# A change to a kernel

A Trainium2 kernel in raw Bass. Each change is traced through the code before it is run; then its result is given, and at the end why.

## The inputs

The reference program's inputs, by name, type and shape:

~~~text
L0_attn_hidden_states: float32 [2, 512, 512]
L0_attn_in_proj_w: float32 [18560, 512]
L0_attn_conv_w: float32 [10240, 1, 4]
L0_attn_conv_b: float32 [10240]
L0_attn_dt_bias: float32 [128]
L0_attn_A_log: float32 [128]
L0_attn_D: float32 [128]
L0_attn_norm_weight: float32 [8192]
L0_attn_out_proj_w: float32 [512, 8192]
L0_ffn_W: float32 [512, 512]
L0_ffn_b: float32 [512]
L0_ffn_A: float32 [64, 512]
L0_ffn_B: float32 [512, 64]
L0_ffn_gate_w: float32 [4, 512]
L0_ffn_gate_b: float32 [4]
~~~

## The kernel

This version passes the check below. Parts that the changes do not touch are left out, as marked.

~~~python
from contextlib import ExitStack
import numpy as np
import concourse.bass as bass
from concourse import mybir
F32 = mybir.dt.float32
F32R = mybir.dt.float32r
ALU = mybir.AluOpType
ACT = mybir.ActivationFunctionType
AXX = mybir.AxisListType.X
P = 128
NB, L, HID = 2, 512, 512
HEADS, HD, STATE, GROUPS, TAPS = 128, 64, 128, 8, 4
INTER = HEADS * HD
GN = GROUPS * STATE
KT = HID // P
NJ = L // P
NS = NJ - 1
STEPS = INTER // P
PER_GROUP = STEPS // GROUPS
EPS = 1e-5
RANKS = (8, 16, 32, 64)
MAXR = RANKS[-1]
NR = len(RANKS)
AG = MAXR + NR
UNITS = 2 * GROUPS + STEPS
LOADS = 1 + GROUPS + STEPS
NPAR = 7
SERIES = (1.0, 0.33333333660263703, 0.1999985316596525, 0.14296178997116357, 0.10853287901120869, 0.11612164608329507)
TOP = len(SERIES) - 1
ACT_XT = NJ
(ACT_ABS, ACT_DE, ACT_AGT, ACT_AGC, ACT_EX, ACT_UT, ACT_E, ACT_DEC, ACT_TAB, ACT_TABD) = range(ACT_XT + 1, ACT_XT + 11)
PRO_ACT = ACT_TABD
(POOL_RSTD, POOL_RSTD2, POOL_ACC), PRO_POOL = range(1, 4), 3
PE_XT = NJ
(PE_DT, PE_AG, PE_AGT, PE_FFN, PE_UT, PE_LORA, PE_CS, PE_TABD) = range(PE_XT + 1, PE_XT + 9)
PRO_PE = PE_TABD
PRO_DVE_VAR1 = NJ + 1
PRO_DVE_VAR = 2 * PRO_DVE_VAR1
PRO_DVE_XN = PRO_DVE_VAR + NJ
PRO_DVE_XT = PRO_DVE_XN + NJ
PRO_DVE_LOG = PRO_DVE_XT + 4 + TOP + 1
PRO_DVE_SC = PRO_DVE_LOG + 4
PRO_DVE_UM = PRO_DVE_SC + 16
PRO_DVE_LORA = PRO_DVE_UM + NJ
PRO_DVE_CS = PRO_DVE_LORA + 3
PRO_DVE_DTT = PRO_DVE_CS + 1
PRO_DVE = PRO_DVE_DTT + 1
DVE_BLOCKS = 1
ACT_BLOCKS = NJ - DVE_BLOCKS
CONST, SCALED, WARM = 6, 3, 12
CR = 4
def mixer_kernel(nc, x, w_step, w_bc, w_dtag, w_out, par, headpar, w_ffn, w_b, b_ffn, b_gate, out):
    with ExitStack() as ctx:
        def sb(name, shape, dt=F32):
            return ctx.enter_context(nc.sbuf_tensor(name, shape, dt))
        def sem(name):
            return ctx.enter_context(nc.semaphore(name))
        cs_dram = nc.dram_tensor("cs_rows", [NB, HEADS, L], F32, kind="Internal").ap()
        ec_dram = nc.dram_tensor("ec_rows", [NB, HEADS, L], F32, kind="Internal").ap()
# ... lines 60 to 70 left out
        xTh = sb("xTh", [P, NB, KT, L], F32R)
        xTl = sb("xTl", [P, NB, KT, L], F32R)
        gt = sb("gt", [P, GROUPS, L])
# ... lines 74 to 79 left out
        acc = sb("acc", [P, NB, NJ, HID])
        raw = sb("raw", [P, 2, 2 * KT * P])
        wh = sb("wh", [P, 2, 2 * KT * P], F32R)
        wl = sb("wl", [P, 2, 2 * KT * P], F32R)
# ... lines 84 to 88 left out
        mt = sb("mt", [P, 2, 2, L])
        cv = sb("cv", [P, 2, L])
        h2 = sb("h2", [P, 2, L])
        xt = sb("xt", [P, NJ, P])
        xd = sb("xd", [P, NS, P])
        S = sb("S", [P, NS, P])
        yo = sb("yo", [P, NS * P])
        tg = sb("tg", [P, L])
        sg = sb("sg", [P, 2, L])
# ... lines 98 to 103 left out
        rr = sb("rr", [P, NJ])
        part = sb("part", [P, ACT_BLOCKS, HID])
# ... lines 106 to 132 left out
        dec, dtd = yo[:, :], S[:, :, :].rearrange("p c k -> p (c k)")
        def bank(name):
            return ctx.enter_context(nc.psum_tensor(name, [P, L], F32))
        bo = [bank(f"bo{j}") for j in range(NJ)]
        bh, bg, bt, by = bank("bh"), bank("bg"), bank("bt"), bank("by")
        bank_b, bank_c, bank_t, bank_s = (bh, bt), (bg, by), (bh, bg), (bh, bt)
        v_bc = sem("v_bc")
        ld_hp, ld_par, ld_wb, const_ok, scaled = (sem(n) for n in ("ld_hp", "ld_par", "ld_wb", "const_ok", "scaled"))
        ld_x, ld_ffn = [[sem(f"ld_x{i}_{h}") for h in range(2)] for i in range(NB)], sem("ld_ffn")
        ld_raw = [sem(f"ld_raw{i}") for i in range(2)]
        ld_rawo = [sem(f"ld_rawo{i}") for i in range(2)]
        ld_cs = [sem(f"ld_cs{i}") for i in range(2)]
        ld_ec = [sem(f"ld_ec{i}") for i in range(2)]
        st_cs, st_out = sem("st_cs"), sem("st_out")
        a_dr, p_acc, t_fin, v_xl = sem("a_dr"), sem("p_acc"), sem("t_fin"), sem("v_xl")
        pv, pa, pp, pe_ = sem("pro_dve"), sem("pro_act"), sem("pro_pool"), sem("pro_pe")
        a_ffn, p_ffn = sem("a_ffn"), sem("p_ffn")
        a_tap, a_th, a_tg, a_rl, a_ex, a_s1, a_xh, a_sq, a_wh, a_wn, a_woh, a_bt = (sem(n) for n in (
            "a_tap", "a_th", "a_tg", "a_rl", "a_ex", "a_s1", "a_xh", "a_sq", "a_wh", "a_wn", "a_woh", "a_bt"))
        p_wl, p_wol, p_xl, p_sqa, p_rr = (sem(n) for n in ("p_wl", "p_wol", "p_xl", "p_sqa", "p_rr"))
        v_tap, v_h2, v_x, v_xd, v_m, v_s, v_y1, v_off, v_add, v_xg, v_sg, v_g, v_ms, v_acc = (sem(n) for n in (
            "v_tap", "v_h2", "v_x", "v_xd", "v_m", "v_s", "v_y1", "v_off", "v_add", "v_xg", "v_sg", "v_g", "v_ms",
            "v_acc"))
        t_b, t_c, t_gm, t_bt, t_hs, t_g, t_t, t_st, t_d, t_off, t_out, t_ss = (sem(n) for n in (
            "t_b", "t_c", "t_gm", "t_bt", "t_hs", "t_g", "t_t", "t_st", "t_d", "t_off", "t_out", "t_ss"))
        def did(n, per=1, k=None):
            return n * per + (CR + (per if k is None else k))
        def landed(n):
            return 16 * (n // 2 + 1)
        def squares(b, m):
            return CR + (b * STEPS + m + 1) - (b * STEPS + m) // PER_GROUP - 1
        def start(eng, sems):
            for s in sems:
                eng.sem_inc(s, CR)
        def has(m):
            return 0 <= m < STEPS
        def bank_y(b, m):
            return bh if b + 1 == NB and m == STEPS - 1 else by
        def bc_unit(b, g, u):
            return 2 * (b * GROUPS + g) + u
        def conv_bc(g, u):
            return cv[:, u, :] if g % 2 == 0 else (sq, sqa)[u]
        def dtag(b):
            return b * LOADS
        def bc(b, g):
            return b * LOADS + 1 + g
        def step(b, m):
            return b * LOADS + 1 + GROUPS + m
        def width(n):
            return KT * (P + AG) if n % LOADS == 0 else 2 * KT * P
        def chunk(c):
            return slice(P * c, P * (c + 1))
        def bank_x(b, j):
            return bo[j] if b == 0 else bank_t[j % 2]
        block = ctx.enter_context(nc.Block())
        @block.sync
        def _(sp):
            def load_x(b):
                for h, half in enumerate((slice(0, 2), slice(2, 4))):
                    sp.dma_start(acc[:, b, half], x[b].rearrange("(j p) d -> p j d", p=P)[:, half, :]) \
                        .then_inc(ld_x[b][h], 16)
            def load_par():
                sp.dma_start(par_sb[:, :, :], par).then_inc(ld_par, 16)
                sp.dma_start(bg_row[:, :], b_gate.unsqueeze(0).broadcast_to([P, NR])).then_inc(ld_par, 16)
            def load_wb():
                for h in range(2):
                    sp.dma_start(w_b_sb[MAXR * h:MAXR * (h + 1), :], w_b).then_inc(ld_wb, 16)
                sp.dma_start(b_row[:, :], b_ffn.unsqueeze(0).broadcast_to([P, HID])).then_inc(ld_wb, 16)
            def load(n):
                r = n % LOADS
                src = w_dtag if r == 0 else w_bc[r - 1] if r <= GROUPS else w_step[r - 1 - GROUPS]
                sp.wait_ge(p_wl, did(n - 2))
                sp.dma_start(raw[:, n % 2, 0:width(n)], src).then_inc(ld_raw[n % 2], 16)
            def store(b):
                last = b * GROUPS + (GROUPS - 1)
                blocks = out[b].rearrange("(j p) d -> p j d", p=P)
                if b + 1 < NB:
                    sp.wait_ge(v_acc, did(last, DVE_BLOCKS))
                    sp.wait_ge(p_acc, did(last, ACT_BLOCKS))
                    sp.dma_start(blocks, acc[:, b, :, :]).then_inc(st_out, 16)
                else:
                    for j in range(NJ):
                        sp.wait_ge(v_acc, did(last, DVE_BLOCKS, j + 1))
                        sp.dma_start(blocks[:, j, :], acc[:, b, j, :]).then_inc(st_out, 16)
            load_x(0)
            sp.dma_start(hp[:, :], headpar).then_inc(ld_hp, 16)
            load(dtag(0))
            load(bc(0, 0))
            for b in range(NB):
                sp.wait_ge(a_ex, did(b * STEPS - 1))
                sp.dma_start(raw_f, w_ffn).then_inc(ld_ffn, 16)
                if b == 0:
                    load_par()
# ... lines 226 to 260 left out
        def _(act):
# ... lines 262 to 264 left out
            def split_hi(n):
                act.wait_ge(ld_raw[n % 2], landed(n))
                act.activation(wh[:, n % 2, 0:width(n)], raw[:, n % 2, 0:width(n)], ACT.Copy).then_inc(a_wh, 1)
            def last_tap(un, u, src):
                act.wait_ge(v_h2, did(un - 2))
                act.activation(cv[:, u, :], src[:, :], ACT.Identity, bias=par_sb[:, un % UNITS, TAPS:TAPS + 1],
                               scale=par_sb[:, un % UNITS, TAPS - 1:TAPS]).then_inc(a_tap, 1)
            def tanh_conv(n, u, dst):
                act.wait_ge(v_tap, did(n, 3))
                act.activation(dst[:, :], cv[:, u, :], ACT.Tanh, scale=0.5).then_inc(a_th, 1)
            def first_tap(b, g, u, src):
                un = b * UNITS + 2 * g + u
                if g != 1:
                    act.wait_ge(v_h2, did(un - 2 if g == 0 else un - 4))
                elif u == 0:
                    act.wait_ge(p_sqa, squares(b - 1, STEPS - 1))
                else:
                    act.wait_ge(t_ss, did(b * GROUPS - 1))
                act.activation(conv_bc(g, u)[:, :], src[:, :], ACT.Identity, bias=par_sb[:, un % UNITS, TAPS:TAPS + 1],
                               scale=par_sb[:, un % UNITS, TAPS - 1:TAPS]).then_inc(a_tap, 1)
            def tanh_bc(b, g, u, dst):
                act.wait_ge(v_bc, did(bc_unit(b, g, u), 3))
                act.activation(dst[:, :], conv_bc(g, u)[:, :], ACT.Tanh, scale=0.5).then_inc(a_th, 1)
            def rises(b, m, h):
                for j in range(NJ):
                    e = act.activation(mt[:, m % 2, h, chunk(j)], cs_row[:, m % 2, h, chunk(j)], ACT.Relu,
                                       bias=cs_tok[:, j, 2 * m + h:2 * m + h + 1], scale=-1.0)
                e.then_inc(a_rl, 1)
            def token_hi(b, j):
                act.wait_ge(pe_, b * PRO_PE + j + 1)
                act.activation(xTh[:, b, :, chunk(j)], bank_x(b, j)[:, :].rearrange("p (k t) -> p k t", k=KT),
                               ACT.Copy).then_inc(pa, 1)
            def split_ffn(b):
                act.wait_ge(ld_ffn, 16 * b + 16)
                act.wait_ge(t_g, did(b * STEPS - 1))
                act.activation(whf[b], raw_f, ACT.Copy).then_inc(a_ffn, 1)
            def dt_parts(b):
                act.wait_ge(pe_, b * PRO_PE + PE_DT)
                act.activation(dm, bh[:, :], ACT.Relu, bias=hp[:, 0:1])
                act.activation(dab, bh[:, :], ACT.Abs, bias=hp[:, 0:1]).then_inc(pa, 1)
                act.wait_ge(pa, b * PRO_ACT + ACT_ABS)
                act.activation(de, dab, ACT.Exp, scale=-1.0).then_inc(pa, 1)
            def drain(g):
                act.wait_ge(p_rr, did(g))
                act.wait_ge(t_out, did(g * PER_GROUP + (PER_GROUP - 1)))
                act.wait_ge(p_acc, did(g - 1, ACT_BLOCKS))
                for j in range(DVE_BLOCKS, NJ):
                    act.activation(part[:, j - DVE_BLOCKS, :], bo[j][:, :], ACT.Identity, scale=rr[:, j:j + 1]) \
                        .then_inc(a_dr, 1)
            def take_b(b, g):
                act.wait_ge(t_bt, did(b * GROUPS + g))
                act.activation(btok[:, g], bo[3][:, 0:NS * P].rearrange("p (c k) -> p c k", c=NS),
                               ACT.Copy).then_inc(a_bt, 1)
            for b in range(NB):
# ... lines 319 to 330 left out
                if b > 0:
                    drain(b * GROUPS - 1)
                act.wait_ge(pv, b * PRO_DVE + PRO_DVE_SC)
                act.activation(ex[:, :, :], sc[:, :, :], ACT.Exp).then_inc(pa, 1)
                for g in range(GROUPS):
                    act.wait_ge(t_b, did(b * GROUPS + g))
# ... lines 337 to 342 left out
                    first_tap(b, g, 1, bank_c[g % 2])
                    split_hi(bc(b, g + 2))
                    if g == 0:
                        act.wait_ge(pe_, b * PRO_PE + PE_UT)
                        act.activation(uT, by[:, :], ACT.Copy).then_inc(pa, 1)
                    tanh_bc(b, g, 0, bank_b[g % 2])
                    if g == 2:
                        act.wait_ge(pv, b * PRO_DVE + PRO_DVE_CS)
                        act.activation(ecT, csT, ACT.Exp).then_inc(pa, 1)
                        for c in range(NS):
                            e = act.activation(dec[:, chunk(c)], csT[:, chunk(c)], ACT.Exp, scale=-1.0,
                                               bias=csT[:, P * c + P - 1:P * c + P])
                        e.then_inc(pa, 1)
                    if g == 4:
                        act.wait_ge(pe_, b * PRO_PE + PE_CS)
                        act.activation(cs_tok[:, :, :], bo[0][:, :].rearrange("p (j h) -> p j h", j=NJ), ACT.Copy)
                        act.activation(dt_tok[:, :, :], bo[1][:, :].rearrange("p (j h) -> p j h", j=NJ), ACT.Copy) \
                            .then_inc(pa, 1)
                    if g == 5:
                        act.wait_ge(pe_, b * PRO_PE + PE_TABD)
                        act.activation(dd_tok[:, :, :], bo[0][:, 0:NS * P].rearrange("p (j h) -> p j h", j=NS), ACT.Copy)
                        act.activation(cd_bc[:, :, :], bo[1][:, 0:(NS - 1) * P].rearrange("p (j h) -> p j h", j=NS - 1),
                                       ACT.Copy).then_inc(pa, 1)
                tanh_bc(b, GROUPS - 1, 1, bank_c[(GROUPS - 1) % 2])
                take_b(b, GROUPS - 3)
                for m in range(-2, STEPS + 2):
# ... lines 369 to 375 left out
                    def weights_and_state():
                        act.wait_ge(ld_rawo[1 - u], landed(n - 1))
                        act.activation(raw_o[:, 1 - u, :], raw_o[:, 1 - u, :], ACT.Identity,
                                       scale=par_sb[:, 2 * GROUPS + m - 1, 6:7]).then_inc(a_wn, 1)
                        act.wait_ge(a_wn, did(n - 1))
                        act.wait_ge(t_out, did(n - 3))
                        act.activation(woh[:, 1 - u, :], raw_o[:, 1 - u, :], ACT.Copy).then_inc(a_woh, 1)
                        act.wait_ge(t_st, did(n - 1))
                        act.wait_ge(t_off, did(n - 2))
                        act.activation(S[:, 0, :], other[:, 0:P], ACT.Copy).then_inc(a_s1, 1)
# ... lines 386 to 407 left out
                            act.wait_ge(p_sqa, squares(b, m - 3))
                            act.activation(sq[:, :], xg[:, u, :], ACT.Square).then_inc(a_sq, 1)
                    if has(m):
                        act.wait_ge(ld_cs[u], landed(n))
                        act.wait_ge(t_d, did(n - 2))
                        rises(b, m, 0)
                        act.wait_ge(t_g, did(n))
                        act.wait_ge(v_sg, did(n - 1))
                        act.activation(tg[:, :], bg[:, :], ACT.Tanh, scale=0.5).then_inc(a_tg, 1)
                        tanh_conv(n, u, mine)
                        if m == 0:
                            take_b(b, GROUPS - 1)
                    if has(m - 1) and not ahead:
                        weights_and_state()
                    if m == STEPS and b + 1 < NB:
                        split_ffn(b + 1)
                    if has(m):
                        rises(b, m, 1)
                        act.wait_ge(a_rl, did(n, 2))
                        act.activation(mt[:, u], mt[:, u], ACT.Exp, scale=-1.0).then_inc(a_ex, 1)
                    if has(m) and (has(m + 2) or b + 1 < NB):
                        act.wait_ge(t_g, did(n))
                        split_hi(step(b, m + 2))
        @block.gpsimd
        def _(pool):
            start(pool, (p_acc, p_wl, p_wol, p_xl, p_sqa, p_rr))
            pool.memset(ident[:, :], 0.0).then_inc(const_ok, 1)
            pool.memset(causal[:, :], 0.25).then_inc(const_ok, 1)
            pool.memset(ones[:, :], 1.0).then_inc(const_ok, 1)
            pool.memset(minus_half[:, :], -0.5).then_inc(const_ok, 1)
# ... lines 438 to 444 left out
            def scale_consts():
                pool.wait_ge(scaled, 1)
                pool.wait_ge(ld_par, 32)
                pool.tensor_scalar(nA[:, 1:2], nA[:, 0:1], -1.0, 1.0, ALU.mult, ALU.mult).then_inc(scaled, 1)
                pool.tensor_scalar(par_sb[:, :, 5:6], par_sb[:, :, 5:6], 0.5, 1.0, ALU.mult, ALU.mult) \
                    .then_inc(scaled, 1)
            def pieces(cols):
                return [slice(c, min(c + 256, cols)) for c in range(0, cols, 256)]
            def split_lo(n):
                pool.wait_ge(a_wh, did(n))
                for cols in pieces(width(n)):
                    e = pool.tensor_tensor(wl[:, n % 2, cols], raw[:, n % 2, cols], wh[:, n % 2, cols].bitcast(F32),
                                           ALU.subtract)
                e.then_inc(p_wl, 1)
            def rms(g):
                pool.wait_ge(v_ms, did(g))
                pool.tensor_tensor(rr[:, :], ms[:, :], minus_half[:, :], ALU.pow).then_inc(p_rr, 1)
            def split_ffn_lo(b, h):
                pool.wait_ge(a_ffn, b + 1)
                for cols in pieces(KT * HID)[4 * h:4 * h + 4]:
                    e = pool.tensor_tensor(wlf[b][:, cols], raw_f[:, cols], whf[b][:, cols].bitcast(F32), ALU.subtract)
                if h == 1:
                    e.then_inc(p_ffn, 1)
            def add_drained(b, g, blocks):
                if g % GROUPS == 0:
                    pool.wait_ge(pp, b * PRO_POOL + POOL_ACC)
                for i in blocks:
                    j = DVE_BLOCKS + i
                    pool.wait_ge(a_dr, did(g, ACT_BLOCKS, i + 1))
                    for cols in pieces(HID):
                        e = pool.tensor_tensor(acc[:, b, j, cols], acc[:, b, j, cols], part[:, i, cols], ALU.add)
                    e.then_inc(p_acc, 1)
            def add_bias(b, j):
                if j == 0:
                    pool.wait_ge(ld_wb, 48)
                    pool.wait_ge(pv, b * PRO_DVE + PRO_DVE_LORA)
                for cols in pieces(HID):
                    e = pool.tensor_tensor(acc[:, b, j, cols], acc[:, b, j, cols], b_row[:, cols], ALU.add)
                if j == NJ - 1:
                    e.then_inc(pp, 1)
            def inverse_dev(b):
                for h in range(2):
                    pool.wait_ge(pv, b * PRO_DVE + PRO_DVE_VAR1 * (h + 1))
                    pool.tensor_tensor(rstd[:, 2 * h:2 * h + 2], ve[:, 2 * h:2 * h + 2], minus_half[:, 0:2], ALU.pow) \
                        .then_inc(pp, 1)
            for b in range(NB):
# ... lines 491 to 501 left out
                if b > 0:
                    add_drained(b - 1, b * GROUPS - 1, range(ACT_BLOCKS))
                for g in range(2, GROUPS):
                    split_lo(bc(b, g))
                for m in range(-2, STEPS + 2):
                    n, u = b * STEPS + m, m % 2
                    if m == STEPS - 4 and b + 1 < NB:
                        inverse_dev(b + 1)
                    if m == STEPS + 1 and b + 1 < NB:
                        split_ffn_lo(b + 1, 0)
                    if has(m - 2) and (b + 1 < NB or has(m - 1)):
                        pool.wait_ge(a_xh, did(n - 2))
                        for cols in pieces(L):
# ... lines 515 to 534 left out
                        add_drained(b, (n - 2) // PER_GROUP - 1, range(ACT_BLOCKS - 1))
                    if has(m - 2) and m > 3 and (m - 3) % PER_GROUP == 0:
                        add_drained(b, (n - 3) // PER_GROUP - 1, (ACT_BLOCKS - 1,))
                    if 2 <= m < 2 + NJ:
                        add_bias(b, m - 2)
            rms(NB * GROUPS - 1)
        @block.tensor
        def _(pe):
            start(pe, (t_b, t_c, t_gm, t_bt, t_hs, t_g, t_t, t_st, t_d, t_off, t_out, t_ss))
            pe.wait_ge(const_ok, CONST)
            for i in range(WARM):
                pe.matmul(by[:, chunk(i % NJ)], ident[:, :], ident[:, :], start=True, stop=True)
            def three(dst, lhs, rhs, stop=True):
                pairs = [(lhs[a], rhs[c]) for a, c in ((0, 0), (0, 1), (1, 0))]
                for n, (a, c) in enumerate(pairs):
                    for k in range(KT):
                        mm = pe.matmul(dst, a(k), c(k), start=(n == 0 and k == 0),
                                       stop=(stop and n == 2 and k == KT - 1))
                return mm
            def weights(w, u, kind):
                return lambda k: w[:, u, (kind * KT + k) * P:(kind * KT + k + 1) * P]
            def tokens(t, b, j=None):
                return lambda k: t[:, b, k, :] if j is None else t[:, b, k, chunk(j)]
            def project(dst, b, u, kind):
                return three(dst[:, :], (weights(wh, u, kind), weights(wl, u, kind)), (tokens(xTh, b), tokens(xTl, b)))
            def turn_tokens(b, j):
                pe.wait_ge(pv, b * PRO_DVE + (PRO_DVE_VAR + j + 1 if b == 0 or j < 2 else PRO_DVE_XN + j - 1))
                for k in range(KT):
                    mm = pe.transpose(bank_x(b, j)[:, chunk(k)], xn[:, j, chunk(k)], ident[:, :])
                mm.then_inc(pe_, 1)
            def project_dt(b):
                pe.wait_ge(p_wl, did(dtag(b)))
                pe.wait_ge(pv, b * PRO_DVE + PRO_DVE_XT)
                three(bh[:, :], tuple((lambda k, w=w: w[:, dtag(b) % 2, chunk(k)]) for w in (wh, wl)),
                      (tokens(xTh, b), tokens(xTl, b))).then_inc(pe_, 1)
            def project_ag(b):
                cols = lambda k: slice(KT * P + AG * k, KT * P + AG * (k + 1))
                three(bg[0:AG, :], tuple((lambda k, w=w: w[:, dtag(b) % 2, cols(k)]) for w in (wh, wl)),
                      (tokens(xTh, b), tokens(xTl, b))).then_inc(pe_, 1)
            def turn_ag(b):
                pe.wait_ge(pa, b * PRO_ACT + ACT_AGT)
                pe.wait_ge(v_xg, did(b * STEPS - 1))
                for j in range(NJ):
                    mm = pe.transpose(by[:, AG * j:AG * (j + 1)], agT[:, chunk(j)], ident[0:AG, 0:AG])
                mm.then_inc(pe_, 1)
            def project_ffn(b):
                pe.wait_ge(p_ffn, b + 1)
                for j in range(NJ):
                    if j < DVE_BLOCKS:
                        pe.wait_ge(v_acc, did(b * GROUPS - 1, DVE_BLOCKS, j + 1))
                    else:
                        pe.wait_ge(a_dr, did(b * GROUPS - 1, ACT_BLOCKS, j - DVE_BLOCKS + 1))
                    mm = three(bo[j][:, :], (tokens(xTh, b, j), tokens(xTl, b, j)),
                               tuple((lambda k, w=w: w[:, HID * k:HID * (k + 1)]) for w in (whf[b], wlf[b])), stop=False)
                mm.then_inc(pe_, 1)
# ... lines 590 to 602 left out
            for b in range(NB):
# ... lines 604 to 654 left out
                for m in range(STEPS + 2):
# ... lines 656 to 658 left out
                    def sum_squares(dst):
                        pe.wait_ge(p_sqa, squares(b, m - 2))
                        for j in range(NJ):
                            mm = pe.matmul(dst[:, j:j + 1], sqa[:, chunk(j)], ones[:, 0:1],
                                           start=True, stop=True)
                        mm.then_inc(t_ss, 1)
# ... lines 665 to 710 left out
                    if b + 1 < NB or m < STEPS:
# ... lines 712 to 715 left out
                        if ends and m < STEPS:
                            pe.wait_ge(v_sg, did(n))
                            sum_squares(bg)
                    if has(m - 1):
# ... lines 720 to 723 left out
                            pe.wait_ge(a_bt, did(b * GROUPS + (GROUPS - 1)))
                        for c in range(NS):
                            mm = pe.matmul(other[:, chunk(c)], btok[:, g, c, :], xd[:, c, :], start=True, stop=True)
                        mm.then_inc(t_st, 1)
                        yb = bank_y(b, m - 1)
                        pe.wait_ge(v_m, did(n - 1))
                        if yb is by:
                            pe.wait_ge(v_xg, did(n - 2))
                        for j in range(NJ):
                            for h in range(2):
                                mm = pe.matmul(yb[HD * h:HD * (h + 1), chunk(j)], xt[:, j, HD * h:HD * (h + 1)],
                                               mt[:, 1 - u, h, chunk(j)], start=True, stop=True)
                        mm.then_inc(t_d, 1)
                    if m == STEPS and b + 1 < NB:
                        project_dt(b + 1)
                    if has(m):
                        pe.wait_ge(v_h2, did(un))
                        for j in range(NJ):
                            mm = pe.transpose(mine[:, chunk(j)], h2[:, u, chunk(j)], ident[:, :])
                        mm.then_inc(t_t, 1)
                    if has(m - 1):
                        pe.wait_ge(v_sg, did(min(n, b * STEPS + STEPS - 1)))
                        pe.wait_ge(v_off, did(n - 2))
                        if ends and m < STEPS:
# ... lines 748 to 766 left out
        def _(dve):
            start(dve, (v_bc, v_tap, v_h2, v_x, v_xd, v_m, v_s, v_y1, v_off, v_add, v_xg, v_sg, v_g, v_ms, v_acc))
            def taps_bc(b, g, u, src):
                q, un = bc_unit(b, g, u), b * UNITS + 2 * g + u
                for k in range(1, TAPS):
                    if k == 1:
                        dve.wait_ge(a_tap, did(un))
                    else:
                        dve.wait_ge(v_bc, did(q, 3, k - 1))
                    dve.scalar_tensor_tensor(out=conv_bc(g, u)[:, k:], in0=src[:, 0:L - k],
                                             scalar=par_sb[:, un % UNITS, TAPS - 1 - k:TAPS - k],
                                             in1=conv_bc(g, u)[:, k:], op0=ALU.mult, op1=ALU.add).then_inc(v_bc, 1)
            def tap(n, un, u, src, k):
                if k == 1:
                    dve.wait_ge(a_tap, did(un))
                else:
                    dve.wait_ge(v_tap, did(n, 3, k - 1))
                dve.scalar_tensor_tensor(out=cv[:, u, k:], in0=src[:, 0:L - k],
                                         scalar=par_sb[:, un % UNITS, TAPS - 1 - k:TAPS - k], in1=cv[:, u, k:],
                                         op0=ALU.mult, op1=ALU.add).then_inc(v_tap, 1)
            def silu_conv(un, conv, src, dst):
                dve.wait_ge(a_th, did(un))
                dve.scalar_tensor_tensor(out=dst, in0=src[:, :], scalar=1.0, in1=conv[:, :],
                                         op0=ALU.add, op1=ALU.mult).then_inc(v_h2, 1)
            def mean_square(g, src):
                dve.wait_ge(t_ss, did(g))
                dve.tensor_scalar(ms[:, :], src[:, 0:NJ], 1.0 / (INTER // GROUPS), 4 * EPS, ALU.mult, ALU.add).then_inc(v_ms, 1)
            def add_group(b, g):
                very_last = g == NB * GROUPS - 1
                dve.wait_ge(p_rr, did(g))
                if g % GROUPS == 0:
                    dve.wait_ge(pp, b * PRO_POOL + POOL_ACC)
                if not very_last:
                    dve.wait_ge(t_out, did(g * PER_GROUP + (PER_GROUP - 1)))
                else:
                    dve.wait_ge(p_acc, did(g - 1, ACT_BLOCKS))
                for j in range(NJ if very_last else DVE_BLOCKS):
                    if very_last:
                        dve.wait_ge(t_fin, j + 1)
                    dve.scalar_tensor_tensor(out=acc[:, b, j, :], in0=bo[j][:, :], scalar=rr[:, j:j + 1],
                                             in1=acc[:, b, j, :], op0=ALU.mult, op1=ALU.add).then_inc(v_acc, 1)
            def next_state(b, i, c, src):
                for h in range(2):
                    cols = slice(HD * h, HD * (h + 1))
                    dve.scalar_tensor_tensor(out=S[:, c, cols], in0=S[:, c - 1, cols],
                                             scalar=cd_bc[:, c - 1, 2 * i + h:2 * i + h + 1],
                                             in1=src[:, P * c + HD * h:P * c + HD * (h + 1)],
                                             op0=ALU.mult, op1=ALU.add).then_inc(v_s, 1)
            done = [0] * NB
            def tick(b, ins):
                done[b] += 1
                ins.then_inc(pv, 1)
            def link(b, ins):
                tick(b, ins)
                dve.wait_ge(pv, b * PRO_DVE + done[b])
            def stats_of(b, j):
                dve.wait_ge(ld_x[b][j // 2], 16)
                tick(b, dve.bn_stats(stats[:, j, :], acc[:, b, j, :]))
            def variance(b, h):
                dve.wait_ge(pv, b * PRO_DVE + done[b])
                for j in (2 * h, 2 * h + 1):
                    tick(b, dve.bn_aggr(mv[:, j, :], stats[:, j, :]))
                dve.wait_ge(pv, b * PRO_DVE + done[b])
                tick(b, dve.tensor_scalar(ve[:, 2 * h:2 * h + 2], mv[:, 2 * h:2 * h + 2, 1], EPS, None, ALU.add))
                assert done[b] == PRO_DVE_VAR1 * (h + 1)
            def norm(b, j):
                dve.wait_ge(pp, b * PRO_POOL + POOL_RSTD + j // 2)
                tick(b, dve.tensor_scalar(xn[:, j, :], acc[:, b, j, :], mv[:, j, 0:1], rstd[:, j:j + 1],
                                          ALU.subtract, ALU.mult))
            def token_lo(b, j):
                dve.wait_ge(pa, b * PRO_ACT + j + 1)
                tick(b, dve.tensor_tensor(xTl[:, b, :, chunk(j)],
                                          bank_x(b, j)[:, :].rearrange("p (k t) -> p k t", k=KT),
                                          xTh[:, b, :, chunk(j)].bitcast(F32), ALU.subtract))
# ... lines 841 to 887 left out
            def add_lora(b):
                dve.wait_ge(pe_, b * PRO_PE + PE_LORA)
                for j in range(NJ):
                    tick(b, dve.tensor_tensor(acc[:, b, j, :], bo[j][:, :], acc[:, b, j, :], ALU.add))
                assert done[b] == PRO_DVE_LORA
            def decays(b):
                link(b, dve.scalar_tensor_tensor(out=dw, in0=dh, scalar=2.0, in1=dm, op0=ALU.mult, op1=ALU.add))
                link(b, dve.tensor_scalar(dh, dw, nA[:, 1:2], None, ALU.mult))
                dve.wait_ge(a_sq, did(b * STEPS - 1))
                dve.wait_ge(p_xl, did(b * STEPS - 1))
                link(b, dve.tensor_tensor_scan(csT, chunked[:, :], dh, 0.0, ALU.mult, ALU.add))
                assert done[b] == PRO_DVE_CS
                link(b, dve.tensor_scalar(dtT, dw, 0.5, None, ALU.mult))
                assert done[b] == PRO_DVE_DTT
            def decays_to_end(b):
                dve.wait_ge(pa, b * PRO_ACT + ACT_DEC)
                dve.wait_ge(t_off, did(b * STEPS - 1))
                link(b, dve.scalar_tensor_tensor(out=dtd, in0=dec, scalar=0.25, in1=dtT[:, 0:NS * P], op0=ALU.mult,
                                                 op1=ALU.mult))
                assert done[b] == PRO_DVE
            def mask_scores(b, g):
                dve.wait_ge(t_gm, did(b * GROUPS + g))
                dve.tensor_tensor(gt[:, g, :].rearrange("p (j c) -> p j c", j=NJ),
                                  bo[2][:, :].rearrange("p (j c) -> p j c", j=NJ),
                                  causal[:, :].unsqueeze(1).broadcast_to([P, NJ, P]), ALU.mult).then_inc(v_g, 1)
            for b in range(NB):
# ... lines 914 to 926 left out
                for g in range(GROUPS):
# ... lines 928 to 933 left out
                    taps_bc(b, g, 1, bank_c[g % 2])
                    if g >= 2:
                        dve.wait_ge(t_bt, did(b * GROUPS + g - 2))
                    silu_conv(un, conv_bc(g, 0), bank_b[g % 2], h2[:, g % 2, :])
                    if g == 1:
                        add_lora(b)
                        decays(b)
                    if g == 3:
                        decays_to_end(b)
                silu_conv(b * UNITS + 2 * GROUPS - 1, conv_bc(GROUPS - 1, 1), bank_c[(GROUPS - 1) % 2], ct[:, GROUPS - 1, :])
                mask_scores(b, GROUPS - 3)
                for m in range(STEPS + 2):
                    n, un, u = b * STEPS + m, b * UNITS + 2 * GROUPS + m, m % 2
                    mine, other = bank_s[u], bank_s[1 - u]
                    ended = (n - 2) // PER_GROUP - 1 if m - 2 >= PER_GROUP and (m - 2) % PER_GROUP == 0 else None
                    heads = slice(2 * m - 2, 2 * m)
                    def y_chain():
                        dve.wait_ge(t_off, did(n - 2))
                        dve.wait_ge(ld_ec[u], 2 * landed(n - 2))
                        dve.tensor_tensor(yo[:, :], bg[:, 0:NS * P], ec_row[:, u, :], ALU.mult).then_inc(v_off, 1)
                        dve.wait_ge(v_off, did(n - 2))
                        dve.wait_ge(v_y1, did(n - 2))
                        yb = bank_y(b, m - 2)
                        dve.tensor_tensor(yb[:, P:], yb[:, P:], yo[:, :], ALU.add).then_inc(v_add, 1)
                        dve.wait_ge(v_add, did(n - 2))
                        dve.wait_ge(p_xl, did(n - 4))
                        dve.wait_ge(a_sq, did(n - 4))
                        dve.tensor_tensor(xg[:, u, :], yb[:, :], sg[:, u, :], ALU.mult).then_inc(v_xg, 1)
                    def take_tokens():
                        dve.wait_ge(t_t, did(n - 1))
                        dve.wait_ge(t_st, did(n - 2))
                        if m == 1:
                            dve.wait_ge(pa, b * PRO_ACT + ACT_TABD)
                        dve.tensor_tensor(xd[:, :, :].rearrange("p j (h c) -> p j h c", h=2),
                                          other[:, 0:NS * P].rearrange("p (j h c) -> p j h c", j=NS, h=2),
                                          dd_tok[:, :, heads].unsqueeze(3).broadcast_to([P, NS, 2, HD]),
                                          ALU.mult).then_inc(v_xd, 1)
                        dve.wait_ge(t_d, did(n - 2))
                        dve.tensor_tensor(xt[:, :, :].rearrange("p j (h c) -> p j h c", h=2),
                                          other[:, :].rearrange("p (j h c) -> p j h c", j=NJ, h=2),
                                          dt_tok[:, :, heads].unsqueeze(3).broadcast_to([P, NJ, 2, HD]),
                                          ALU.mult).then_inc(v_x, 1)
                    def mask_decays():
                        dve.wait_ge(a_ex, did(n - 1))
                        dve.wait_ge(v_g, did(b * GROUPS + min(m - 1, GROUPS - 1)))
                        dve.tensor_tensor(mt[:, 1 - u], mt[:, 1 - u],
                                          gt[:, (m - 1) % GROUPS, :].unsqueeze(1).broadcast_to([P, 2, L]),
                                          ALU.mult).then_inc(v_m, 1)
                    ahead = m == STEPS and b + 1 == NB
                    if ahead:
                        take_tokens()
                        mask_decays()
                    if has(m - 2):
                        y_chain()
                    if m == STEPS and b + 1 < NB:
                        token_lo(b + 1, 0)
                        token_lo(b + 1, 1)
                    if has(m - 1) and not ahead:
# ... lines 992 to 999 left out
                    if has(m):
                        for k in range(1, TAPS):
                            tap(n, un, u, mine, k)
                        if m == 0:
                            dve.wait_ge(t_bt, did(b * GROUPS + GROUPS - 2))
                            mask_scores(b, GROUPS - 2)
                        dve.wait_ge(a_tg, did(n))
                        dve.scalar_tensor_tensor(out=sg[:, u, :], in0=tg[:, :], scalar=1.0, in1=bg[:, :],
                                                 op0=ALU.add, op1=ALU.mult).then_inc(v_sg, 1)
                        dve.wait_ge(t_t, did(n - 2))
                        if m == 1:
                            dve.wait_ge(t_bt, did(b * GROUPS + GROUPS - 1))
                        silu_conv(un, cv[:, u, :], mine, h2[:, u, :])
                        if m == 0:
                            mask_scores(b, GROUPS - 1)
                        if m - 2 >= 0 and (m - 2) % PER_GROUP == PER_GROUP - 1:
                            mean_square((n - 2) // PER_GROUP, bg)
                    if b + 1 < NB and STEPS - 12 <= m < STEPS - 6:
                        h, part_of = divmod(m - (STEPS - 12), 3)
# ... lines 1019 to 1038 left out
_HEADS = [h for i in range(STEPS) for h in (16 * (i // 8) + i % 8, 16 * (i // 8) + i % 8 + 8)]
_INS = ["x", "w_step", "w_bc", "w_dtag", "w_out", "par", "headpar", "w_ffn", "w_b", "b_ffn", "b_gate"]
def kernel(**inputs):
# ... lines 1042 to 1048 left out
    def by_d(rows):
        return rows.reshape(-1, P, KT, P).transpose(0, 3, 2, 1)
# ... lines 1051 to 1055 left out
    heads = np.stack([np.repeat(at["attn_D"], HD), at["attn_norm_weight"]], axis=1)
# ... lines 1057 to 1072 left out
    for name in _INS:
        a = np.ascontiguousarray(given[name])
        arrays[f"in_{name}"] = a
        args.append(nc.dram_tensor(f"in_{name}", a.shape, F32, kind="ExternalInput").ap())
    out = nc.dram_tensor("out_dram", (NB, L, HID), F32, kind="ExternalOutput").ap()
# ... lines 1078 to 1081 left out
~~~

## The check

Each version is built for the chip and then run in the instruction-level simulator with its race detector on. The run must end, and the outputs must be finite and agree with the reference within bounds. A version can fail by a data race, a semaphore race, a deadlock, NaN or inf, wrong values, a read of memory that it has not written, or a refusal by the build. The simulator fills memory that was never written with NaN and refuses most reads of bytes that still belong to an earlier tile. The race detector takes semaphore waits and drains, with what follows from them, as order. Queue order serves between TensorE's matmuls and transposes, except in the row-tile case below; on another engine it does not order a compute instruction's write after an earlier compute instruction's read, whatever the distance. It also counts as data races, when nothing orders them, two engines on one PSUM bank and 32-partition quadrant, reads included; two matmuls from different row tiles of one tiling mode into one bank and quadrant; and two Pool instructions in which different Q7 cores both read or both write the same 16 partitions, the cores being counted from each operand's start partition. A wait on an engine's compute instruction covers its earlier compute instructions. Most reads of SBUF or PSUM bytes last written under another tensor's name are refused, padding included.

## Change 1, to the kernel above

~~~diff
--- before.py
+++ after.py
@@ -136,9 +136,9 @@
         bo = [bank(f"bo{j}") for j in range(NJ)]
         bh, bg, bt, by = bank("bh"), bank("bg"), bank("bt"), bank("by")
         bank_b, bank_c, bank_t, bank_s = (bh, bt), (bg, by), (bh, bg), (bh, bt)
-        v_bc = sem("v_bc")
+        v_bc, p_m = sem("v_bc"), sem("p_m")
         ld_hp, ld_par, ld_wb, const_ok, scaled = (sem(n) for n in ("ld_hp", "ld_par", "ld_wb", "const_ok", "scaled"))
-        ld_x, ld_ffn = [[sem(f"ld_x{i}_{h}") for h in range(2)] for i in range(NB)], sem("ld_ffn")
+        ld_x, ld_ffn = [[sem(f"ld_x{i}_{j}") for j in range(NJ)] for i in range(NB)], sem("ld_ffn")
         ld_raw = [sem(f"ld_raw{i}") for i in range(2)]
         ld_rawo = [sem(f"ld_rawo{i}") for i in range(2)]
         ld_cs = [sem(f"ld_cs{i}") for i in range(2)]
@@ -188,9 +188,8 @@
         @block.sync
         def _(sp):
             def load_x(b):
-                for h, half in enumerate((slice(0, 2), slice(2, 4))):
-                    sp.dma_start(acc[:, b, half], x[b].rearrange("(j p) d -> p j d", p=P)[:, half, :]) \
-                        .then_inc(ld_x[b][h], 16)
+                for j in range(NJ):
+                    sp.dma_start(acc[:, b, j, :], x[b, chunk(j), :]).then_inc(ld_x[b][j], 16)
             def load_par():
                 sp.dma_start(par_sb[:, :, :], par).then_inc(ld_par, 16)
                 sp.dma_start(bg_row[:, :], b_gate.unsqueeze(0).broadcast_to([P, NR])).then_inc(ld_par, 16)
@@ -211,8 +210,11 @@
                     sp.wait_ge(p_acc, did(last, ACT_BLOCKS))
                     sp.dma_start(blocks, acc[:, b, :, :]).then_inc(st_out, 16)
                 else:
-                    for j in range(NJ):
-                        sp.wait_ge(v_acc, did(last, DVE_BLOCKS, j + 1))
+                    for j in (1, 2, 0, 3):
+                        if j == 0:
+                            sp.wait_ge(p_acc, did(last, ACT_BLOCKS, 1))
+                        else:
+                            sp.wait_ge(v_acc, did(last, DVE_BLOCKS, j))
                         sp.dma_start(blocks[:, j, :], acc[:, b, j, :]).then_inc(st_out, 16)
             load_x(0)
             sp.dma_start(hp[:, :], headpar).then_inc(ld_hp, 16)
@@ -346,7 +348,7 @@
                         act.wait_ge(pe_, b * PRO_PE + PE_UT)
                         act.activation(uT, by[:, :], ACT.Copy).then_inc(pa, 1)
                     tanh_bc(b, g, 0, bank_b[g % 2])
-                    if g == 2:
+                    if g == 3:
                         act.wait_ge(pv, b * PRO_DVE + PRO_DVE_CS)
                         act.activation(ecT, csT, ACT.Exp).then_inc(pa, 1)
                         for c in range(NS):
@@ -411,10 +413,13 @@
                         act.wait_ge(ld_cs[u], landed(n))
                         act.wait_ge(t_d, did(n - 2))
                         rises(b, m, 0)
+                        if m < 2:
+                            tanh_conv(n, u, mine)
                         act.wait_ge(t_g, did(n))
                         act.wait_ge(v_sg, did(n - 1))
                         act.activation(tg[:, :], bg[:, :], ACT.Tanh, scale=0.5).then_inc(a_tg, 1)
-                        tanh_conv(n, u, mine)
+                        if m >= 2:
+                            tanh_conv(n, u, mine)
                         if m == 0:
                             take_b(b, GROUPS - 1)
                     if has(m - 1) and not ahead:
@@ -428,6 +433,10 @@
                     if has(m) and (has(m + 2) or b + 1 < NB):
                         act.wait_ge(t_g, did(n))
                         split_hi(step(b, m + 2))
+            act.wait_ge(p_rr, did(NB * GROUPS - 1))
+            act.wait_ge(t_fin, 1)
+            act.wait_ge(p_acc, did(NB * GROUPS - 2, ACT_BLOCKS))
+            act.activation(part[:, 0, :], bo[0][:, :], ACT.Identity, scale=rr[:, 0:1]).then_inc(a_dr, 1)
         @block.gpsimd
         def _(pool):
             start(pool, (p_acc, p_wl, p_wol, p_xl, p_sqa, p_rr))
@@ -505,6 +514,13 @@
                     split_lo(bc(b, g))
                 for m in range(-2, STEPS + 2):
                     n, u = b * STEPS + m, m % 2
+                    if m == STEPS and b + 1 == NB:
+                        pool.wait_ge(a_ex, did(n - 1))
+                        pool.wait_ge(v_g, did(b * GROUPS + (GROUPS - 1)))
+                        for cols in pieces(L):
+                            e = pool.tensor_tensor(mt[:, 1 - u, 1, cols], mt[:, 1 - u, 1, cols],
+                                                   gt[:, (m - 1) % GROUPS, cols], ALU.mult)
+                        e.then_inc(p_m, 1)
                     if m == STEPS - 4 and b + 1 < NB:
                         inverse_dev(b + 1)
                     if m == STEPS + 1 and b + 1 < NB:
@@ -538,6 +554,10 @@
                     if 2 <= m < 2 + NJ:
                         add_bias(b, m - 2)
             rms(NB * GROUPS - 1)
+            pool.wait_ge(a_dr, did(NB * GROUPS - 1, ACT_BLOCKS, 1))
+            for cols in pieces(HID):
+                e = pool.tensor_tensor(acc[:, NB - 1, 0, cols], acc[:, NB - 1, 0, cols], part[:, 0, cols], ALU.add)
+            e.then_inc(p_acc, 1)
         @block.tensor
         def _(pe):
             start(pe, (t_b, t_c, t_gm, t_bt, t_hs, t_g, t_t, t_st, t_d, t_off, t_out, t_ss))
@@ -563,10 +583,19 @@
                     mm = pe.transpose(bank_x(b, j)[:, chunk(k)], xn[:, j, chunk(k)], ident[:, :])
                 mm.then_inc(pe_, 1)
             def project_dt(b):
-                pe.wait_ge(p_wl, did(dtag(b)))
-                pe.wait_ge(pv, b * PRO_DVE + PRO_DVE_XT)
-                three(bh[:, :], tuple((lambda k, w=w: w[:, dtag(b) % 2, chunk(k)]) for w in (wh, wl)),
-                      (tokens(xTh, b), tokens(xTl, b))).then_inc(pe_, 1)
+                pe.wait_ge(pa, b * PRO_ACT + ACT_XT)
+                if b > 0:
+                    pe.wait_ge(pv, b * PRO_DVE + PRO_DVE_XN + NJ - 1)
+                pe.wait_ge(a_wh, did(dtag(b)))
+                for n, (w, t) in enumerate(((wh, xTh), (wl, xTh), (wh, xTl))):
+                    if n == 1:
+                        pe.wait_ge(p_wl, did(dtag(b)))
+                    if n == 2:
+                        pe.wait_ge(pv, b * PRO_DVE + PRO_DVE_XT)
+                    for k in range(KT):
+                        mm = pe.matmul(bh[:, :], w[:, dtag(b) % 2, chunk(k)], t[:, b, k, :], start=(n == 0 and k == 0),
+                                       stop=(n == 2 and k == KT - 1))
+                mm.then_inc(pe_, 1)
             def project_ag(b):
                 cols = lambda k: slice(KT * P + AG * k, KT * P + AG * (k + 1))
                 three(bg[0:AG, :], tuple((lambda k, w=w: w[:, dtag(b) % 2, cols(k)]) for w in (wh, wl)),
@@ -727,6 +756,8 @@
                         mm.then_inc(t_st, 1)
                         yb = bank_y(b, m - 1)
                         pe.wait_ge(v_m, did(n - 1))
+                        if m == STEPS and b + 1 == NB:
+                            pe.wait_ge(p_m, 1)
                         if yb is by:
                             pe.wait_ge(v_xg, did(n - 2))
                         for j in range(NJ):
@@ -800,7 +831,7 @@
                     dve.wait_ge(t_out, did(g * PER_GROUP + (PER_GROUP - 1)))
                 else:
                     dve.wait_ge(p_acc, did(g - 1, ACT_BLOCKS))
-                for j in range(NJ if very_last else DVE_BLOCKS):
+                for j in range(1, NJ) if very_last else range(DVE_BLOCKS):
                     if very_last:
                         dve.wait_ge(t_fin, j + 1)
                     dve.scalar_tensor_tensor(out=acc[:, b, j, :], in0=bo[j][:, :], scalar=rr[:, j:j + 1],
@@ -820,7 +851,7 @@
                 tick(b, ins)
                 dve.wait_ge(pv, b * PRO_DVE + done[b])
             def stats_of(b, j):
-                dve.wait_ge(ld_x[b][j // 2], 16)
+                dve.wait_ge(ld_x[b][j], 16)
                 tick(b, dve.bn_stats(stats[:, j, :], acc[:, b, j, :]))
             def variance(b, h):
                 dve.wait_ge(pv, b * PRO_DVE + done[b])
@@ -937,11 +968,12 @@
                     silu_conv(un, conv_bc(g, 0), bank_b[g % 2], h2[:, g % 2, :])
                     if g == 1:
                         add_lora(b)
+                    if g == 2:
                         decays(b)
-                    if g == 3:
+                    if g == 4:
                         decays_to_end(b)
+                mask_scores(b, GROUPS - 3)
                 silu_conv(b * UNITS + 2 * GROUPS - 1, conv_bc(GROUPS - 1, 1), bank_c[(GROUPS - 1) % 2], ct[:, GROUPS - 1, :])
-                mask_scores(b, GROUPS - 3)
                 for m in range(STEPS + 2):
                     n, un, u = b * STEPS + m, b * UNITS + 2 * GROUPS + m, m % 2
                     mine, other = bank_s[u], bank_s[1 - u]
@@ -973,16 +1005,16 @@
                                           other[:, :].rearrange("p (j h c) -> p j h c", j=NJ, h=2),
                                           dt_tok[:, :, heads].unsqueeze(3).broadcast_to([P, NJ, 2, HD]),
                                           ALU.mult).then_inc(v_x, 1)
-                    def mask_decays():
+                    def mask_decays(heads=2):
                         dve.wait_ge(a_ex, did(n - 1))
                         dve.wait_ge(v_g, did(b * GROUPS + min(m - 1, GROUPS - 1)))
-                        dve.tensor_tensor(mt[:, 1 - u], mt[:, 1 - u],
-                                          gt[:, (m - 1) % GROUPS, :].unsqueeze(1).broadcast_to([P, 2, L]),
+                        dve.tensor_tensor(mt[:, 1 - u, 0:heads], mt[:, 1 - u, 0:heads],
+                                          gt[:, (m - 1) % GROUPS, :].unsqueeze(1).broadcast_to([P, heads, L]),
                                           ALU.mult).then_inc(v_m, 1)
                     ahead = m == STEPS and b + 1 == NB
                     if ahead:
                         take_tokens()
-                        mask_decays()
+                        mask_decays(1)
                     if has(m - 2):
                         y_chain()
                     if m == STEPS and b + 1 < NB:
@@ -1003,13 +1035,21 @@
                         if m == 0:
                             dve.wait_ge(t_bt, did(b * GROUPS + GROUPS - 2))
                             mask_scores(b, GROUPS - 2)
-                        dve.wait_ge(a_tg, did(n))
-                        dve.scalar_tensor_tensor(out=sg[:, u, :], in0=tg[:, :], scalar=1.0, in1=bg[:, :],
-                                                 op0=ALU.add, op1=ALU.mult).then_inc(v_sg, 1)
-                        dve.wait_ge(t_t, did(n - 2))
-                        if m == 1:
-                            dve.wait_ge(t_bt, did(b * GROUPS + GROUPS - 1))
-                        silu_conv(un, cv[:, u, :], mine, h2[:, u, :])
+                        def gate_product():
+                            dve.wait_ge(a_tg, did(n))
+                            dve.scalar_tensor_tensor(out=sg[:, u, :], in0=tg[:, :], scalar=1.0, in1=bg[:, :],
+                                                     op0=ALU.add, op1=ALU.mult).then_inc(v_sg, 1)
+                        def conv_product():
+                            dve.wait_ge(t_t, did(n - 2))
+                            if m == 1:
+                                dve.wait_ge(t_bt, did(b * GROUPS + GROUPS - 1))
+                            silu_conv(un, cv[:, u, :], mine, h2[:, u, :])
+                        if m < 2:
+                            conv_product()
+                            gate_product()
+                        else:
+                            gate_product()
+                            conv_product()
                         if m == 0:
                             mask_scores(b, GROUPS - 1)
                         if m - 2 >= 0 and (m - 2) % PER_GROUP == PER_GROUP - 1:
~~~

### Trace

**Step 1. Hunks, in order.**
1. Adds semaphore `p_m`; `ld_x` becomes one semaphore per batch and block (4 to 8).
2. `load_x` issues four loads of 128 rows.
3. Final `store` goes in order 1, 2, 0, 3; block 0 waits on `p_acc`, the others on `v_acc` with k=j.
4. ACT takes `ecT` and `dec` at g=3 instead of 2.
5. For m<2, ACT's `tanh_conv` runs before the gate tanh.
6. ACT gains a final drain of `bo[0]` into `part[:,0]`.
7. Pool masks `mt[:,1-u,1]` at the last batch's m=64 and increments `p_m`.
8. Pool adds `part[:,0]` into `acc[:,1,0]` at the end.
9. `project_dt` splits its waits by pass.
10. PE waits `p_m` before the last t_d.
11. `add_group` for the last group handles j=1..3.
12. `stats_of` waits on `ld_x[b][j]`.
13. DVE `decays` moves from g=1 to 2, `decays_to_end` from 3 to 4; `mask_scores(5)` moves ahead of the last silu.
14. `mask_decays(heads)` masks one or two heads.
15. `gate_product` and `conv_product` swap for m<2.

**Step 2. Loads.** Does each block's statistic wait for its own bytes? `x[b, chunk(j), :]` is [128,512], the same shape as `acc[:, b, j, :]`, and increments `ld_x[b][j]` by 16. `stats_of` waits 16 on that semaphore. Each semaphore has one DMA, so partial completions cannot mix. Later readers of `acc` follow DVE's statistics through `pv` or `pp`. Five more semaphores fit in the 256 on the core, of which some are reserved.

**Step 3. Final counts.** NB*GROUPS-1 = 15 and CR = 4. `v_acc` holds 4+15 = 19 after group 14. The last group adds three, for j=1,2,3, reaching 20, 21, 22. The store waits `did(15,1,j)` = 19+j: 20, 21, 22. These match. `p_acc` holds 4+45 = 49 after group 14; the new add makes 50, and `did(15,3,1)` = 45+4+1 = 50. `a_dr` is likewise 49, then 50, and Pool waits for 50. No value is unreachable.

**Step 4. The new drain's hazards.** `part[:,0]` was read by Pool for group 14; ACT waits `p_acc` ≥ `did(14,3)` = 42+7 = 49, the last of those adds. `rr` is final after `p_rr` for 15. `bo[0]` is read after `t_fin` ≥ 1, the same threshold DVE used for j=0. DVE meanwhile starts with `bo[1]`, under `t_fin` ≥ 2, a different bank. `Identity` from PSUM to SBUF is legal on ACT.

**Step 5. Is Pool's write of `acc[:,1,0]` ordered after DVE's write of group 14?** DVE issues `add_group` 14 before `mean_square(15)`. `rms(15)` on Pool waits `v_ms` for 15, and a wait on an engine's compute instruction covers its earlier compute instructions. So the group-14 addition is complete. Pool operands are all SBUF, as the Trainium skill's PSUM page requires of GpSimd. The store of block 0 waits on the add itself.

**Step 6. Split mask.** At m=64, b=1: n=128, u=0, so the buffer is `mt[:,1]`. DVE uses `0:1`, with `gt[:,7]` broadcast to [P,1,L]. Pool uses index 1, with `gt[:,63%8=7]`. Both wait `a_ex` `did(127)` and `v_g` for group 15. The halves are disjoint. PE waits `v_m` and `p_m` ≥ 1; `p_m` starts at 0 and gets one increment, on the second 256-column piece, after the first on the same engine. Parameter `heads` is local to `mask_decays`; `take_tokens` still sees the outer slice.

**Step 7. Can Pool's wait on `a_ex(127)` close a cycle?** ACT produces it in its m=63 iteration. There it needs t_out of 124 (local 60), whose low part Pool gives at m=62, and `p_sqa` for m-3 = 60, also earlier. Work delayed in Pool's m=64 concerns step 62's product and step 63's output weights. Nothing printed before `a_ex(127)` needs it.

**Step 8. `project_dt`.** First pass reads `wh` and `xTh`: it waits `a_wh` for dtag and `pa` ≥ b*PRO_ACT+4, all four `token_hi`. Second reads `wl` after `p_wl`. Third reads `xTl` after PRO_DVE_XT. For b=1 `bh` also held transposed blocks 0 and 2. Is `token_lo(2)` finished before the overwrite? PRO_DVE_XT = XN+4 is the last `token_lo`, so XN+3 is `token_lo(2)`. `token_lo(3)` still reads `bg`, another bank, and `project_ag` writes `bg` only after the third-pass wait. ACT's read of `bh` is covered by ACT_XT. For b=0 the blocks sat in `bo`. One start and one stop remain, so accumulation is intact.

**Step 9. Swapped m<2 products.** At m=0 ACT: `rises`, `tanh_conv` after `v_tap(n,3)`, then t_g, `v_sg(n-1)`, `a_tg`. DVE: taps, mask 6, conv on `a_th`, gate on `a_tg`. Taps need nothing from `a_tg`, so no circle. At m=1 conv waits t_bt for group 7 before `v_sg(1)`. PE must have issued that transpose already: its m=1 state matmuls wait `a_bt` for group 7, before the `v_h2` and `v_sg` waits. `take_b(7)` still follows at ACT's m=0. `tg` is rewritten only after `v_sg(n-1)`. `h2` keeps its t_t and t_bt waits. PE still waits `v_sg(n)` before reusing `bg`. Increment order of `a_th`, `v_h2` and `v_sg` is unchanged.

**Step 10. `mask_scores(5)` before the last silu.** Could a wait on `v_g(5)` have covered the silu? That silu reads `by` and `sqa` and writes `ct[7]`. The next printed PE write of `by` follows `v_m`, later on DVE. Group 5's scores use `ct[5]`, so the needed values are already older. Silu(7,0) already waited t_bt for 5. The left-out t_gm lines are not guessed at.

**Step 11. Shifted decays.** DVE tick order stays LORA, CS, DTT, PRO_DVE, so the asserts hold. Pool's `add_bias` waits LORA, unmoved. ACT at g=3 waits CS, from DVE g=2; DVE at g=4 waits ACT_DEC, from ACT g=3; ACT takes PE_CS at g=4 and PE_TABD at g=5, after tanh of that group. In these loops each dependency goes backward: DVE's silu(4,0) needs tanh(4,0), which precedes ACT's PE_CS wait. PE_TABD overwrites `bo[0]` after that take, and `decays_to_end` at g=4 depends on nothing later. `dec` (`yo`) and `dtd` (`S`) are not touched by B/C convolutions; `S` keeps its t_off wait. `ACT_*` order is UT, E, DEC, TAB, TABD, unchanged.

**Step 12. Remaining question.** SP stores of `csT` and `ecT` and PE's transposes of `csT` are left out. A store placed ahead of `load(bc(b,4))` or `load(bc(b,5))` would now cycle, since ACT's `split_hi(bc(b,g+2))` precedes the tanh. No printed line shows such placement.

**Step 13. Weighing.** No fault follows from printed lines. The riskiest new access is Pool's write of `acc[:,1,0]`, closed by `pool.wait_ge(v_ms, did(g))` and the `a_dr` wait. The residual risk is a deadlock in left-out prologue ordering around the moved decays. The forecast is a pass.

Verdict before the run: it passes the check (chance of passing: 80 in 100).

### Result

The version passed the check.

## Why change 1 passed

A near version failed with a data race:

~~~text
PsumBankConflict: PSUM bank conflict (core 0): PE WRITE(bh) and the earlier DVE READ(bh) both use PSUM bank 4, partitions 0-31, and nothing orders them: the earlier instruction is DVE instruction #1176 and engine PE is only synchronized with DVE instructions through #1175.
Prior Instruction I-21085 : DVE TensorTensor wait:S[pro_act]>=17 out=[dt.float32r@xTl_set+2304:[[4096, 128], [512, 4], [1, 128]]] in=[dt.float32@bh_set:[[512, 128], [1, 512]], dt.float32@xTh_set+2304:[[4096, 128], [512, 4], [1, 128]]] op=AluOpType.subtract  update:S[pro_dve]++1
[cut]
~~~

From that version to this one:

~~~diff
--- before.py
+++ after.py
@@ -585,4 +585,6 @@
             def project_dt(b):
                 pe.wait_ge(pa, b * PRO_ACT + ACT_XT)
+                if b > 0:
+                    pe.wait_ge(pv, b * PRO_DVE + PRO_DVE_XN + NJ - 1)
                 pe.wait_ge(a_wh, did(dtag(b)))
                 for n, (w, t) in enumerate(((wh, xTh), (wl, xTh), (wh, xTl))):
~~~

The narrowest place is the early first pass of `project_dt(1)`, which writes `bh`. In batch 1, `bank_x` puts token blocks 0 and 2 in `bh`, and both ACT's `token_hi` and DVE's `token_lo` read them.

The wait for `ACT_XT` covers ACT's reads, but not DVE's read in `token_lo(2)`. For DVE, `PRO_DVE_XN` is 14 and `token_lo(j)` is tick 14+j+1, so `token_lo(2)` is tick 17. The added `PRO_DVE_XN + NJ - 1` is also 17. `token_lo(3)`, tick 18, reads `bg`, so the first pass need not wait for it.

The near version lacks just that wait. Its message names the pair: PE WRITE(bh) against a DVE subtract waiting `pro_act>=17`, with output at `xTl_set+2304`. 17 is PRO_ACT 14 plus j+1 with j=2, and 2304 is 2048 for batch 1 plus 256 for block 2. PE is synchronized one instruction short.

The kernel before the change waited `PRO_DVE_XT`, 18, ahead of every pass. The rule is in the message and in the Trainium skill's PSUM page: two engines on one bank and quadrant need order. In batch 0 the blocks sit in `bo`, so no such wait is needed.

The trace in hindsight. Step 8 decided it: it asked whether `token_lo(2)` ends before `bh` is overwritten and placed that read at XN+3, though it did not quote the `if b > 0` wait. Step 13 named Pool's write of `acc[:,1,0]` as riskiest; the near run shows how thin the `bh` protection is.

Steps resting partly on left-out lines: 5 (where `add_group` and the last `mean_square` are called), 7 (the `p_wol` work), 8 (the call of `project_ag`), 9 (the condition on `a_bt`), 10 (unprinted writes of `by`) and 11 (PE's `bo[0]` writes). The pass settles step 12's doubt about store placement and these orders for the simulator; a chip run is not run.

To carry over. When the first matmul of a PSUM group is moved ahead of a wait, list every engine that still reads that bank's previous contents, and check that a remaining wait covers the last read of each.
